# Removal of unused names from a three-phase ViT kernel: dtype constants, a link constant, selection-phase semaphores, and a parameter of the feed-forward weighting step

A Trainium2 kernel in raw Bass, reviewed for correctness before it was run.

## The reference

~~~python
import numpy as np
import jax
import jax.numpy as jnp
def _softmax(x, axis=-1):
    return jax.nn.softmax(x, axis=axis)
def _gelu(x):
    return jax.nn.gelu(x, approximate=True)
def _silu(x):
    return jax.nn.silu(x)
def _sigmoid(x):
    return jax.nn.sigmoid(x)
def _layernorm(x, axis=-1, eps=1e-5):
    m = jnp.mean(x, axis=axis, keepdims=True)
    v = jnp.var(x, axis=axis, keepdims=True)
    return (x - m) / jnp.sqrt(v + eps)
def _scatter_add(tgt, idx, src, axis=0):
    return tgt.at[idx].add(src)
def _segment_sum(src, seg, n):
    return jax.ops.segment_sum(src, seg, n)
kernel_name = 'mk_vit_tower_cls_d1_tok_img256_0c0ded'
def setup_inputs(seed: int = 0):
    np.random.seed(seed)
    _w = jnp.asarray
    def _rec_inputs():
        import jax
        import jax.numpy as jnp
        _rk = jax.random.key(seed)
        x = (-0.000209053 + 0.999977 * jax.random.normal(jax.random.fold_in(_rk, 1), (16, 256, 56, 56), jnp.float32))
        cls_tok = 0.02 * jax.random.normal(jax.random.fold_in(_rk, 5), (1, 1, 256), jnp.float32)
        return x, cls_tok
    x, cls_tok = _rec_inputs()
    def _L0_tok_setup():
        import jax, jax.numpy as jnp
        import numpy as np
        B, EMB, HT, WD = (32, 256, 56, 56)
        NH, WS, SHIFTED = (8, 4, True)
        def _rel_indices(ws):
            coords = np.array([[i, j] for i in range(ws) for j in range(ws)])
            rel = coords[None, :, :] - coords[:, None, :] + ws - 1
            return jnp.asarray(rel)
        def _shift_masks(ws):
            m = np.zeros((ws * ws, ws * ws), np.float32)
            s = ws * (ws // 2)
            m[-s:, :-s] = -np.inf
            m[:-s, -s:] = -np.inf
            col = m.reshape(ws, ws, ws, ws).transpose(1, 0, 3, 2).reshape(ws * ws, ws * ws)
            return (jnp.asarray(m), jnp.asarray(col))
        key = jax.random.key(seed)
        ks = jax.random.split(key, 6)
        x = jax.random.normal(ks[0], (B, EMB, HT, WD), jnp.float32)
        s = 1.0 / np.sqrt(EMB)
        w1 = jax.random.uniform(ks[1], (3 * EMB, EMB), jnp.float32, -s, s)
        b1 = jax.random.uniform(ks[2], (3 * EMB,), jnp.float32, -s, s)
        w2 = jax.random.uniform(ks[3], (EMB, EMB), jnp.float32, -s, s)
        b2 = jax.random.uniform(ks[4], (EMB,), jnp.float32, -s, s)
        pos_emb = jax.random.normal(ks[5], (2 * WS - 1, 2 * WS - 1), jnp.float32)
        return {'x': x, 'w1': w1, 'b1': b1, 'w2': w2, 'b2': b2, 'pos_emb': pos_emb}
    _L0_tok_all = _L0_tok_setup()
    _L0_tok_in = {k: v for k, v in _L0_tok_all.items() if k in ('w1', 'b1', 'w2', 'b2', 'pos_emb', )}
    del _L0_tok_all
    def _L0_attn_setup():
        import jax, jax.numpy as jnp
        import numpy as np
        DIM = 256
        HEADS = 4
        DIM_HEAD = 32
        NUM_MEM = 4
        HIDDEN = HEADS * DIM_HEAD
        SCALE = DIM_HEAD ** (-0.5)
        def rmsnorm(x, g):
            n = jnp.linalg.norm(x, axis=-1, keepdims=True)
            return x / jnp.maximum(n, 1e-12) * g * x.shape[-1] ** 0.5
        key = jax.random.key(seed)
        ks = jax.random.split(key, 8)
        B, N = (4, 16384)
        return {'x': jax.random.normal(ks[0], (B, N, DIM), jnp.float32), 't': jax.random.normal(ks[1], (B,), jnp.float32), 'w_qkv': jax.random.normal(ks[2], (DIM, 3 * HIDDEN), jnp.float32) * 0.02, 'mem_kv': jax.random.normal(ks[3], (2, HEADS, DIM_HEAD, NUM_MEM), jnp.float32), 'w_out': jax.random.normal(ks[4], (HIDDEN, DIM), jnp.float32) * 0.02, 'b_out': jnp.zeros((DIM,), jnp.float32), 'g_out': jnp.ones((DIM,), jnp.float32), 'g_pre': jnp.ones((DIM,), jnp.float32)}
    _L0_attn_all = _L0_attn_setup()
    _L0_attn_in = {k: v for k, v in _L0_attn_all.items() if k in ('t', 'w_qkv', 'mem_kv', 'w_out', 'b_out', 'g_out', 'g_pre', )}
    del _L0_attn_all
    def _L0_ffn_setup():
        import jax, jax.numpy as jnp
        import numpy as np
        B, S, D = (8, 4096, 256)
        H = 4 * D
        CAPACITY = 0.5
        key = jax.random.key(seed)
        ks = jax.random.split(key, 6)
        x = jax.random.normal(ks[0], (B, S, D), dtype=jnp.float32)
        attention_mask = jnp.zeros((B, 1, 1, S), dtype=jnp.float32)
        wr = jax.random.normal(ks[1], (D, 1), dtype=jnp.float32) * 0.02
        br = jnp.zeros((1,), dtype=jnp.float32)
        w1 = jax.random.normal(ks[2], (D, H), dtype=jnp.float32) * 0.02
        b1 = jnp.zeros((H,), dtype=jnp.float32)
        w2 = jax.random.normal(ks[3], (H, D), dtype=jnp.float32) * 0.02
        b2 = jnp.zeros((D,), dtype=jnp.float32)
        return {'x': x, 'attention_mask': attention_mask, 'wr': wr, 'br': br, 'w1': w1, 'b1': b1, 'w2': w2, 'b2': b2}
    _L0_ffn_all = _L0_ffn_setup()
    _L0_ffn_in = {k: v for k, v in _L0_ffn_all.items() if k in ('attention_mask', 'wr', 'br', 'w1', 'b1', 'w2', 'b2', )}
    del _L0_ffn_all
    return {
        "x": x,
        "cls_tok": cls_tok,
        "L0_tok_w1": _L0_tok_in["w1"],
        "L0_tok_b1": _L0_tok_in["b1"],
        "L0_tok_w2": _L0_tok_in["w2"],
        "L0_tok_b2": _L0_tok_in["b2"],
        "L0_tok_pos_emb": _L0_tok_in["pos_emb"],
        "L0_attn_t": _L0_attn_in["t"],
        "L0_attn_w_qkv": _L0_attn_in["w_qkv"],
        "L0_attn_mem_kv": _L0_attn_in["mem_kv"],
        "L0_attn_w_out": _L0_attn_in["w_out"],
        "L0_attn_b_out": _L0_attn_in["b_out"],
        "L0_attn_g_out": _L0_attn_in["g_out"],
        "L0_attn_g_pre": _L0_attn_in["g_pre"],
        "L0_ffn_attention_mask": _L0_ffn_in["attention_mask"],
        "L0_ffn_wr": _L0_ffn_in["wr"],
        "L0_ffn_br": _L0_ffn_in["br"],
        "L0_ffn_w1": _L0_ffn_in["w1"],
        "L0_ffn_b1": _L0_ffn_in["b1"],
        "L0_ffn_w2": _L0_ffn_in["w2"],
        "L0_ffn_b2": _L0_ffn_in["b2"],
    }
def reference(x, cls_tok, L0_tok_w1, L0_tok_b1, L0_tok_w2, L0_tok_b2, L0_tok_pos_emb, L0_attn_t, L0_attn_w_qkv, L0_attn_mem_kv, L0_attn_w_out, L0_attn_b_out, L0_attn_g_out, L0_attn_g_pre, L0_ffn_attention_mask, L0_ffn_wr, L0_ffn_br, L0_ffn_w1, L0_ffn_b1, L0_ffn_w2, L0_ffn_b2):
    import jax
    import jax.numpy as jnp
    def _L0_tok_ref(x, w1, b1, w2, b2, pos_emb):
        import jax, jax.numpy as jnp
        import numpy as np
        B, EMB, HT, WD = (32, 256, 56, 56)
        NH, WS, SHIFTED = (8, 4, True)
        def _rel_indices(ws):
            coords = np.array([[i, j] for i in range(ws) for j in range(ws)])
            rel = coords[None, :, :] - coords[:, None, :] + ws - 1
            return jnp.asarray(rel)
        def _shift_masks(ws):
            m = np.zeros((ws * ws, ws * ws), np.float32)
            s = ws * (ws // 2)
            m[-s:, :-s] = -np.inf
            m[:-s, -s:] = -np.inf
            col = m.reshape(ws, ws, ws, ws).transpose(1, 0, 3, 2).reshape(ws * ws, ws * ws)
            return (jnp.asarray(m), jnp.asarray(col))
        b, c, ht, wd = x.shape
        ws, nh = (WS, NH)
        e = c // nh
        xt = x.reshape(b, c, ht * wd).transpose(0, 2, 1)
        qkv = xt @ w1.T + b1
        qkv = qkv.reshape(b, ht, wd, c, 3)
        if SHIFTED:
            qkv = jnp.roll(qkv, (-ws // 2, -ws // 2), axis=(1, 2))
        Wh, Ww = (ht // ws, wd // ws)
        qkv = qkv.reshape(b, Wh, ws, Ww, ws, e, nh, 3)
        qkv = qkv.transpose(0, 6, 1, 3, 2, 4, 5, 7).reshape(b, nh, Wh, Ww, ws * ws, e, 3)
        Q, K, V = (qkv[..., 0], qkv[..., 1], qkv[..., 2])
        scale = jnp.sqrt(jnp.float32(c / nh))
        wei = jnp.einsum('bhijpe,bhijqe->bhijpq', Q, K) / scale
        rel = _rel_indices(ws)
        wei = wei + pos_emb[rel[..., 0], rel[..., 1]]
        if SHIFTED:
            row_mask, col_mask = _shift_masks(ws)
            wei = wei.at[:, :, -1, :].add(row_mask)
            wei = wei.at[:, :, :, -1].add(col_mask)
        attn = jax.nn.softmax(wei, axis=-1)
        out = jnp.einsum('bhijpq,bhijqe->bhijpe', attn, V)
        out = out.reshape(b, nh, Wh, Ww, ws, ws, e)
        out = out.transpose(0, 2, 4, 3, 5, 1, 6).reshape(b, ht, wd, nh * e)
        out = out.reshape(b, ht * wd, c)
        return out @ w2.T + b2
    def _L0_attn_ref(x, t, w_qkv, mem_kv, w_out, b_out, g_out, g_pre):
        import jax, jax.numpy as jnp
        import numpy as np
        DIM = 256
        HEADS = 4
        DIM_HEAD = 32
        NUM_MEM = 4
        HIDDEN = HEADS * DIM_HEAD
        SCALE = DIM_HEAD ** (-0.5)
        def rmsnorm(x, g):
            n = jnp.linalg.norm(x, axis=-1, keepdims=True)
            return x / jnp.maximum(n, 1e-12) * g * x.shape[-1] ** 0.5
        b, n, c = x.shape
        xn = rmsnorm(x, g_pre)
        qkv = xn @ w_qkv
        q, k, v = jnp.split(qkv, 3, axis=-1)
        def to_heads(z):
            return z.reshape(b, n, HEADS, DIM_HEAD).transpose(0, 2, 3, 1)
        q, k, v = map(to_heads, (q, k, v))
        mk = jnp.broadcast_to(mem_kv[0], (b, HEADS, DIM_HEAD, NUM_MEM))
        mv = jnp.broadcast_to(mem_kv[1], (b, HEADS, DIM_HEAD, NUM_MEM))
        k = jnp.concatenate([mk, k], axis=-1)
        v = jnp.concatenate([mv, v], axis=-1)
        q = jax.nn.softmax(q, axis=-2) * SCALE
        k = jax.nn.softmax(k, axis=-1)
        context = jnp.einsum('bhdn,bhen->bhde', k, v)
        out = jnp.einsum('bhde,bhdn->bhen', context, q)
        out = out.transpose(0, 3, 1, 2).reshape(b, n, HIDDEN)
        out = rmsnorm(out @ w_out + b_out, g_out)
        return out + x
    def _L0_ffn_ref(x, attention_mask, wr, br, w1, b1, w2, b2):
        import jax, jax.numpy as jnp
        import numpy as np
        B, S, D = (8, 4096, 256)
        H = 4 * D
        CAPACITY = 0.5
        b, s, d = x.shape
        weights = (jnp.einsum('bsd,do->bso', x, wr) + br)[..., 0]
        k = max(1, int(CAPACITY * s))
        kk = k - 1 if k > 1 else 1
        _, idx = jax.lax.top_k(weights, k)
        sel_idx = idx[:, :kk]
        sel = jnp.take_along_axis(x, sel_idx[:, :, None], axis=1)
        h = jax.nn.gelu(jnp.einsum('bkd,dh->bkh', sel, w1) + b1)
        y = jnp.einsum('bkh,hd->bkd', h, w2) + b2
        w_sel = jnp.take_along_axis(weights, sel_idx, axis=1)
        y = y * w_sel[..., None]
        batch_idx = jnp.arange(b)[:, None]
        processed = jnp.zeros_like(x).at[batch_idx, sel_idx].set(y)
        return processed + x
    h = _L0_tok_ref(x, L0_tok_w1, L0_tok_b1, L0_tok_w2, L0_tok_b2, L0_tok_pos_emb)
    h = jnp.concatenate([jnp.broadcast_to(cls_tok, (h.shape[0], 1, h.shape[2])), h], axis=1)
    h = h + _L0_attn_ref(_layernorm(h, axis=-1), L0_attn_t, L0_attn_w_qkv, L0_attn_mem_kv, L0_attn_w_out, L0_attn_b_out, L0_attn_g_out, L0_attn_g_pre)
    h = h + _L0_ffn_ref(_layernorm(h, axis=-1), L0_ffn_attention_mask, L0_ffn_wr, L0_ffn_br, L0_ffn_w1, L0_ffn_b1, L0_ffn_w2, L0_ffn_b2)
    return h
_drawn_inputs = setup_inputs
def setup_inputs(seed=0):
    import zlib
    import numpy as np
    out = dict(_drawn_inputs(seed))
    spreads = {'L0_attn_b_out': (0.0, 0.1),
     'L0_attn_g_out': (1.0, 0.2),
     'L0_attn_g_pre': (1.0, 0.6),
     'L0_ffn_b1': (0.0, 0.8),
     'L0_ffn_b2': (0.0, 0.8)}
    factors = {'cls_tok': 4.689,
     'L0_attn_mem_kv': 8.0,
     'L0_ffn_wr': 4.847,
     'L0_ffn_w1': 7.271,
     'L0_ffn_w2': 6.7}
    for name, (base, spread) in spreads.items():
        noise = np.random.default_rng([zlib.crc32(name.encode()), seed]).standard_normal(out[name].shape)
        drawn = base * np.exp(spread * noise) if base else spread * noise
        out[name] = jnp.asarray(drawn.astype(out[name].dtype))
    for name, factor in factors.items():
        out[name] = (out[name] * factor).astype(out[name].dtype)
    return out
~~~

## The kernel before

This version passed the check below.

Parts that the change does not touch are left out, as marked.

~~~python
from contextlib import ExitStack
import concourse.bass as bass
from concourse import mybir
from concourse.bass import ds
ALU = mybir.AluOpType
ACT = mybir.ActivationFunctionType
F32 = mybir.dt.float32
BF16 = mybir.dt.bfloat16
FP16 = mybir.dt.float16
F32R = mybir.dt.float32r
I32 = mybir.dt.int32
AX = mybir.AxisListType.X
NB, C, HT, WD = 16, 256, 56, 56
WS, NH, E = 4, 8, 32
NWR = HT // WS
STEP = WS * WD
NTOK = HT * WD + 1
BLK = 32
NJ = STEP // BLK
TT = STEP // 2
KC = C // 128
NS = NB * NWR
HID, NMEM = 128, 4
KCOL = NTOK + NMEM
FF = 1024
NHB = FF // 128
KK = int(0.5 * NTOK) - 1
NSEL = NB * KK
NPAIR = (NSEL + 255) // 256
SLOTS = NPAIR * 2
SEG = 400
LASTROW = NTOK - 7 * SEG
EPS = 1e-5
TINY2 = 1e-12 ** 2 / C
NEG = -1e30
ISC = float(1.0 / (E ** 0.5))
QSC = float(E ** -0.5)
OUTLAG = 3 + NWR
RING = 17
CR = 4
def link(eng, ins, sem, value):
    ins.then_inc(sem, 1)
    eng.wait_ge(sem, value)
def pool_waits(nc, dot, n):
    nc.gpsimd.tensor_tensor(dot[:, n:n + 1], dot[:, 0:1], dot[:, 0:1], ALU.add)
def upper_part(nc, high, x):
    return nc.vector.tensor_copy(high, x)
def lower_part(nc, low, x, high):
    return nc.vector.tensor_tensor(low, x, high.bitcast(F32), ALU.subtract)
def split_matmul(nc, out, stationary, moving, start, stop):
    (sh, sl), (mh, ml) = stationary, moving
    nc.tensor.matmul(out, sh, mh, start=start, stop=False)
    nc.tensor.matmul(out, sh, ml, start=False, stop=False)
    return nc.tensor.matmul(out, sl, mh, start=False, stop=stop)
def schedule(eng, body):
    stages = ("proj", "attn", "mix", "lin", "tq")
# ... lines 57 to 72 left out
    with eng.Fori(2, NB - 1) as b:
        base = eng.snap(b * NWR)
        with eng.Fori(6, NWR - 1, 2) as i:
            F = eng.snap(base + i)
# ... lines 77 to 92 left out
def attention_program(nc, A):
    out, x2d, wd, clsd = A["out"], A["x2d"], A["wd"], A["clsd"]
    with ExitStack() as ctx:
        def sb(name, shape, dt=F32):
            return ctx.enter_context(nc.sbuf_tensor(name, shape, dt))
        bank = [ctx.enter_context(nc.psum_tensor(f"bank{n}", [128, 512], F32)) for n in range(8)]
# ... lines 99 to 110 left out
        sc = sb("sc", [128, 2 * NJ, BLK]); scs = sb("scs", [128, 2 * NJ, BLK])
        pr = sb("pr", [128, 2 * NJ, BLK]); prn = sb("prn", [128, 2 * NJ, BLK])
        smx = sb("smx", [128, 2 * NJ]); ssm = sb("ssm", [128, 2 * NJ]); srec = sb("srec", [128, 2 * NJ])
        pT = sb("pT", [128, 2, 2 * NJ, BLK])
# ... lines 115 to 123 left out
        kT = sb("kT", [128, KCOL]); kcst = sb("kcst", [128, 1 + NMEM])
        vst = sb("vst", [TT, 2 * NWR + 1, HID]); kN = sb("kN", [TT, 2, 4 * 128])
        kmx = sb("kmx", [128, 2]); nkmx = sb("nkmx", [128, 1]); ksum = sb("ksum", [128, 1]); krc = sb("krc", [128, 1])
        ctxT = sb("ctxT", [128, 128]); Mw = sb("Mw", [128, C]); Mq = sb("Mq", [128, C]); boq = sb("boq", [128, C])
        qch = sb("qch", [128, 2, STEP], F32R); qcl = sb("qcl", [128, 2, STEP], F32R)
        w2h = sb("tw2h", [128, KC, C], F32R); w2l = sb("tw2l", [128, KC, C], F32R)
        wlh = sb("wlh", [128, KC, 256], F32R); wll = sb("wll", [128, KC, 256], F32R)
        xnh = sb("xnh", [128, KC, STEP], F32R); xnl = sb("xnl", [128, KC, STEP], F32R)
        oh = sb("oh", [128, 2, STEP], F32R); ol = sb("ol", [128, 2, STEP], F32R)
        Mh = sb("Mh", [128, C], F32R); Ml = sb("Ml", [128, C], F32R)
        ob = sb("ob", [TT, 2, C]); osq = sb("osq", [TT, 2, C]); oss = sb("oss", [TT, 2])
        onr = sb("onr", [TT, 2]); ors = sb("ors", [TT, 2]); v2 = sb("v2", [TT, 2]); ou = sb("ou", [TT, 2, C])
        h2 = sb("h2", [TT, 2, C]); bst2 = sb("bst2", [TT, 2, 6]); mv2 = sb("mv2", [TT, 2, 2]); r2 = sb("r2", [TT, 2])
        x2 = sb("x2", [TT, 2, 2, C]); bs = sb("bs", [TT, 2, 2, C]); wj = sb("wj", [TT, 2, C])
        ws0 = sb("ws0", [TT, 2]); wsv = sb("wsv", [TT, 2, 2])
        clsq = sb("clsq", [128, 1]); clso = sb("clso", [1, 2, C]); pdot = sb("pdot", [1, 8]); vdot = sb("vdot", [1, 4])
        clss = sb("clss", [TT, C]); clsr = sb("clsr", [TT, C])
        S = {}
        steps = dict(tensor="q_ps k_ps v_ps sc_ps pv_ps w2_ps tx_ps lin_ps lk_ps tq_ps o2_ps".split(),
                     scalar="qb k_lin sm_e o_t xnt q_cp v_cp k_cp qm_e q_t o2_q s1_d".split(),
                     vector="vb sm_a sm_s sm_p sm_t h_a ln_v v2_d ln_s xn_d qm_s qm_d u_d x2_d w_dn".split(),
                     gpsimd="ln_p or_p r2_p qc_h qc_d xl_d ol_d h2_d bs_d".split())
        for n in sum(steps.values(), []) + ("or_c x_ld0 x_ld1 w_ld ini sm_c ln_c qm_c o2_c st_d0 st_d1 ctx_m ctx_e ctx_t "
                                            "ctx_n ctx_ps ctx_c ctx_x ctx_mp ctx_mw cls_ps cls_c cls_st kc_d "
                                            "bv_d bv_p set_d set_p set_a set_g tbl_d fin_x fin_p fin_ld fin_d fin_a fin_st").split():
            S[n] = ctx.enter_context(nc.semaphore(n))
        def at(eng, name, s):
            eng.wait_ge(S[name], s + (1 + CR))
        x_ld, st_d = (S["x_ld0"], S["x_ld1"]), (S["st_d0"], S["st_d1"])
        def stored(eng, e, s):
            eng.wait_ge(st_d[e], (s - e) * 24 + 48)
        def credit(eng, who):
            for n in steps[who]:
                eng.sem_inc(S[n], CR)
        loads = [(w1T, "w1T"), (b1c, "b1c"), (w2T, "w2T"), (b2r, "b2r"), (posr, "posr"), (tbl, "mask"),
                 (ident, "ident"), (gpre, "gpre"), (wlin, "wlin"), (wout, "wout"), (hmask, "hmask"),
                 (bor, "bor"), (gor, "gor"), (wrr, "wrr"), (brr, "brr"), (clsr, "clsr")]
        W_ALL = 16 * (len(loads) + 3)
        LN_LINKS = 12
        def layer_norm_1(h, par, lnk, done, powered, free):
            for t in range(2):
                ins = nc.vector.bn_stats(bst[:, t, :], h[:, t, :])
            lnk(ins, 1)
            nc.vector.tensor_copy(vdot[:, 1:2], vdot[:, 0:1])
            for t in range(2):
                ins = nc.vector.bn_aggr(mv[:, t, :], bst[:, t, :])
            lnk(ins, 2)
            mean, var = mv[:, :, 0], mv[:, :, 1]
            lnk(nc.vector.tensor_scalar(pwi[:, 0:2], var, EPS, None, ALU.add), 3)
            lnk(nc.vector.reciprocal(rcv[:], pwi[:, 0:2]), 4)
            nc.vector.scalar_tensor_tensor(out=pwi[:, 2:4], in0=var, scalar=TINY2 * EPS, in1=rcv[:],
                                           op0=ALU.max, op1=ALU.mult).then_inc(*done("ln_v"))
            powered()
            nc.vector.tensor_scalar(asc[:, par, :], pwo[:, 0:2], 1.0, None, ALU.add)
            nc.vector.scalar_tensor_tensor(out=nmr[:, par, :], in0=mean, scalar=-1.0, in1=pwo[:, 0:2],
                                           op0=ALU.mult, op1=ALU.mult).then_inc(*done("ln_s"))
            lnk(nc.vector.tensor_tensor(gsc[:], pwo[:, 0:2], pwo[:, 2:4], ALU.mult), 5)
            free()
            for t in range(2):
                ins = nc.vector.tensor_scalar(xn[:, t, :], h[:, t, :], mv[:, t, 0:1], gsc[:, t:t + 1],
                                              ALU.subtract, ALU.mult)
            ins.then_inc(*done("xn_d"))
        def group(ap):
            return ap[:].rearrange("p (g o) -> p g o", o=1).broadcast_to([ap.shape[0], ap.shape[1], 32])
        def transpose_xn(pe):
            for t in range(2):
                for k in range(KC):
                    ins = nc.tensor.transpose(P_T[:, k * STEP + t * TT:k * STEP + (t + 1) * TT],
                                              xn[:, t, k * 128:(k + 1) * 128], ident[0:TT, 0:TT])
            return ins
        def lin_qv(pe):
            for t in range(2):
                for k in range(KC):
                    ins = split_matmul(nc, P_LIN[0:TT, t * 256:(t + 1) * 256],
                                       [x[:, k, t * TT:(t + 1) * TT] for x in (xnh, xnl)],
                                       [w[:, k, :] for w in (wlh, wll)], k == 0, k == KC - 1)
            return ins
# ... lines 201 to 297 left out
        with nc.Block() as block:
            @block.sync
            def _(sp):
# ... lines 301 to 304 left out
                def body(F, b, i, e, on):
# ... lines 306 to 317 left out
                    if "fin" in on:
# ... lines 319 to 324 left out
                        sp.dma_start(w1d[ds(w0, STEP)]
                                     .rearrange("(t p) -> p t", p=TT), wsv[:, e, :],
                                     allow_slow_non_contiguous=True).then_inc(st_d[e], 16)
                schedule(sp, body)
                for e in range(2):
# ... lines 330 to 382 left out
            def _(act):
                def body(F, b, i, e, on):
# ... lines 385 to 418 left out
                    if "attn" in on:
                        s = F - 1
                        at(act, "sm_s", s)
                        at(act, "sm_p", s - 1)
                        nc.scalar.activation(pr[:], scs[:], ACT.Exp).then_inc(S["sm_e"], 1)
                    if "mix" in on:
                        s = F - 2
# ... lines 426 to 481 left out
            def _(pe):
# ... lines 483 to 489 left out
                def scores(e, m):
                    for n in range(m * NJ, (m + 1) * NJ):
                        ins = nc.tensor.matmul(P_SC[:, n * BLK:(n + 1) * BLK],
                                               qblk[:, e, n, :, :].rearrange("p h q -> p (h q)"),
                                               klin[:, e, m, (n - m * NJ) * BLK:(n - m * NJ + 1) * BLK],
                                               start=True, stop=True)
                    return ins
                def attend(e, m):
                    for n in range(m * NJ, (m + 1) * NJ):
                        ins = nc.tensor.matmul(P_PV[:, n * BLK:(n + 1) * BLK],
                                               vblk[:, e, n, :, :].rearrange("p h q -> p (h q)"),
                                               pT[:, e, n, :], start=True, stop=True)
                    return ins
                def mix(F, on):
# ... lines 504 to 513 left out
                def body(F, b, i, e, on):
# ... lines 515 to 547 left out
                    if "ctx" in on:
# ... lines 549 to 554 left out
                        def turn(g):
                            if g >= 2:
                                pe.wait_ge(S["ctx_n"], b * 8 - 8 + g - 1)
                            P = P_LK if g % 2 else P_K
# ... lines 559 to 585 left out
                    if "ctx" in on:
                        pe.wait_ge(S["ctx_x"], b)
                        nc.tensor.matmul(P_LK[:, 0:C], ctxT[:], wout[:], start=True, stop=True).then_inc(S["ctx_mp"], 1)
                    if "ctx" in on:
                        mix(F, on)
                        pe.wait_ge(S["ctx_mw"], b)
                        nc.tensor.matmul(P_LK[0:1, 0:C], clsq[:], Mw[:], start=True, stop=True).then_inc(S["cls_ps"], 1)
                    if "out" in on:
                        s = F - OUTLAG
# ... lines 595 to 599 left out
                        for t in range(2):
                            ins = split_matmul(nc, P_K[0:TT, t * C:(t + 1) * C],
                                               [q[:, e, t * TT:(t + 1) * TT] for q in (qch, qcl)],
                                               [Mh[:], Ml[:]], True, True)
                        ins.then_inc(S["o2_ps"], 1)
                    if "lin" in on:
# ... lines 606 to 619 left out
            def _(dve):
# ... lines 621 to 645 left out
                def body(F, b, i, e, on):
# ... lines 647 to 686 left out
                    if "attn" in on:
                        s, p = F - 1, 1 - e
                        at(dve, "sm_e", s)
                        link(dve, nc.vector.tensor_reduce(ssm[:], pr[:], AX, ALU.add), S["sm_c"], s * 3 + 2)
                        link(dve, nc.vector.reciprocal(srec[:], ssm[:]), S["sm_c"], s * 3 + 3)
                        nc.vector.tensor_tensor(prn[:], pr[:], group(srec), ALU.mult).then_inc(S["sm_p"], 1)
                        at(dve, "sm_p", s)
                        at(dve, "pv_ps", s - 2)
# ... lines 695 to 753 left out
        G = NB
        with nc.Block() as block:
            @block.sync
            def _(sp):
# ... lines 758 to 760 left out
                sp.dma_start(x2d[:, 0, :], x2[0:G, 0, 0, :]).then_inc(S["fin_st"], 16)
                sp.dma_start(wd[:, 0:1], wsv[0:G, 0, 0:1], allow_slow_non_contiguous=True)\
                    .then_inc(S["fin_st"], 16)
                sp.wait_ge(S["fin_st"], 48)
# ... lines 765 to 786 left out
                lnk(nc.vector.scalar_tensor_tensor(out=ou[0:G, 0, :], in0=ob[0:G, 1, :], scalar=ors[0:G, 0:1],
                                                   in1=gor[0:G], op0=ALU.mult, op1=ALU.mult))
                lnk(nc.vector.tensor_tensor(h2[0:G, 0, :], ou[0:G, 0, :], clss[0:G], ALU.add))
                lnk(nc.vector.bn_stats(bst2[0:G, 0, :], h2[0:G, 0, :]))
                lnk(nc.vector.bn_aggr(mv2[0:G, 0, :], bst2[0:G, 0, :]))
                lnk(nc.vector.tensor_scalar(v2[0:G, 0:1], mv2[0:G, 0, 1:2], EPS, None, ALU.add))
                dve.wait_ge(S["fin_p"], 2)
                nc.vector.tensor_scalar(x2[0:G, 0, 0, :], h2[0:G, 0, :], mv2[0:G, 0, 0:1], r2[0:G, 0:1],
                                        ALU.subtract, ALU.mult).then_inc(S["fin_x"], 1)
                dve.wait_ge(S["fin_x"], 1)
                nc.vector.tensor_tensor(bs[0:G, 0, 0, :], h2[0:G, 0, :], x2[0:G, 0, 0, :], ALU.add)
                nc.vector.tensor_tensor_reduce(wj[0:G, 0, :], x2[0:G, 0, 0, :], wrr[0:G, :], 1.0, 0.0, ALU.mult,
                                               ALU.add, ws0[0:G, 0:1]).then_inc(S["fin_x"], 1)
                dve.wait_ge(S["fin_x"], 2)
                nc.vector.tensor_scalar(wsv[0:G, 0, 0:1], ws0[0:G, 0:1], brr[0:G, 0:1], None, ALU.add)\
                    .then_inc(S["fin_d"], 1)
def select_program(nc, A, ctx):
    wd = A["wd"]
    def sb(name, shape, dt=F32):
        return ctx.enter_context(nc.sbuf_tensor(name, shape, dt))
    ids = sb("ids", [128, SLOTS], I32)
    with ExitStack() as tmp:
        def tb(name, shape, dt=F32):
            return tmp.enter_context(nc.sbuf_tensor(name, shape, dt))
        wt = tb("wt", [128, SEG]); same = tb("same", [128, 128]); before = tb("before", [128, 128])
        allb = tb("allb", [128, 128]); iot = tb("iot", [128, SLOTS])
        idf = tb("idf", [128, SEG])
        bits = tb("bits", [128, 32], I32); u = tb("u", [128, 1], I32); cand = tb("cand", [128, 1], I32)
        msk = tb("msk", [128, 1], I32); thr = tb("thr", [128, 1], I32); okm = tb("okm", [128, 1], I32)
        cnt = tb("cnt", [128, 1]); junk = tb("junk", [128, SEG]); ones = tb("ones", [128, SEG]); zer = tb("zer", [128, SEG])
        gt = tb("gt", [128, SEG]); eq = tb("eq", [128, SEG]); esc = tb("esc", [128, SEG]); seleq = tb("seleq", [128, SEG])
        sel = tb("sel", [128, SEG]); psc = tb("psc", [128, SEG]); pos = tb("pos", [128, SEG]); poi = tb("poi", [128, SEG], I32)
        pdi = tb("pdi", [128, SEG], I32); pmi = tb("pmi", [128, SEG], I32); pdf = tb("pdf", [128, SEG]); pmf = tb("pmf", [128, SEG])
        room = tb("room", [128, 1]); room1 = tb("room1", [128, 1])
        UN = 4
        onL = tb("onL", [128, UN, 128]); onR = tb("onR", [128, UN, SLOTS])
        P_C = tmp.enter_context(nc.psum_tensor("p_cnt", [128, 512], F32))
        P_L = tmp.enter_context(nc.psum_tensor("p_list", [128, 512], F32))
        S = {n: tmp.enter_context(nc.semaphore("sel_" + n)) for n in "ld c cn cp n r rd pr prd l0 l mm lst".split()}
        loads = [(wt, wd.rearrange("b (s f) -> (b s) f", s=8)), (same, A["same"]), (before, A["before"]), (allb, A["allb"]),
                 (iot, A["iota"]), (idf, A["idf"]), (bits, A["bits"])]
        thf = thr[:].bitcast(F32)
        with nc.Block() as block:
            @block.sync
            def _(sp):
                for dst, src in loads:
                    sp.dma_start(dst[:], src).then_inc(S["ld"], 16)
                sp.wait_ge(S["ld"], 16 * len(loads))
            @block.vector
            def _(dve):
                dve.wait_ge(S["ld"], 16 * len(loads))
                PER = 5
                def lnk(ins, v):
                    link(dve, ins, S["c"], v)
                def threshold(key, v):
                    lnk(nc.vector.tensor_scalar(msk[:], key[:], 31, -1, ALU.arith_shift_right, ALU.bitwise_xor), v + 1)
                    lnk(nc.vector.scalar_tensor_tensor(out=thr[:], in0=msk[:], scalar=-2147483648, in1=key[:],
                                                       op0=ALU.bitwise_or, op1=ALU.bitwise_xor), v + 2)
                nc.vector.memset(u[:], 0)
                nc.vector.memset(ones[:], 1.0)
                lnk(nc.vector.memset(zer[:], 0.0), 1)
                with dve.Fori(0, 31, 2) as r2:
                    for k in range(2):
                        r = r2 + k
                        v = r * PER + 1
                        bit = bits[:, ds(r, 1)]
                        lnk(nc.vector.tensor_tensor(cand[:], u[:], bit, ALU.bitwise_or), v + 1)
                        threshold(cand, v + 1)
                        nc.vector.scalar_tensor_tensor(out=junk[:], in0=wt[:], scalar=thf[:, 0:1], in1=ones[:],
                                                       op0=ALU.is_ge, op1=ALU.mult, accum_out=cnt[:])\
                            .then_inc(S["cn"], 1)
                        dve.wait_ge(S["cp"], r + 1)
                        lnk(nc.vector.tensor_scalar(okm[:], P_C[:, 0:1], float(KK), -1.0, ALU.is_ge, ALU.mult), v + 4)
                        lnk(nc.vector.scalar_tensor_tensor(out=u[:], in0=okm[:], scalar=bit, in1=u[:],
                                                           op0=ALU.bitwise_and, op1=ALU.bitwise_or), v + 5)
                v = 32 * PER + 1
                threshold(u, v)
                nc.vector.scalar_tensor_tensor(out=gt[:], in0=wt[:], scalar=thf[:, 0:1], in1=ones[:], op0=ALU.is_gt,
                                               op1=ALU.mult, accum_out=cnt[:]).then_inc(S["cn"], 1)
                lnk(nc.vector.tensor_scalar(eq[:], wt[:], thf[:, 0:1], None, ALU.is_equal), v + 3)
                nc.vector.tensor_tensor_scan(esc[:], eq[:], zer[:], 0.0, ALU.add, ALU.add).then_inc(S["cn"], 1)
                dve.wait_ge(S["cp"], 34)
                lnk(nc.vector.tensor_scalar(room[:], P_C[:, 0:1], -1.0, float(KK), ALU.mult, ALU.add), v + 4)
                lnk(nc.vector.tensor_tensor(room1[:], room[:], P_C[:, 1:2], ALU.subtract), v + 5)
                lnk(nc.vector.scalar_tensor_tensor(out=seleq[:], in0=esc[:], scalar=room1[:, 0:1], in1=eq[:],
                                                   op0=ALU.is_le, op1=ALU.mult), v + 6)
                lnk(nc.vector.tensor_tensor(sel[:], gt[:], seleq[:], ALU.add), v + 7)
                nc.vector.tensor_tensor_scan(psc[:], sel[:], zer[:], 0.0, ALU.add, ALU.add).then_inc(S["cn"], 1)
                dve.wait_ge(S["cp"], 35)
                lnk(nc.vector.tensor_copy(room[:], P_C[:, 2:3]), v + 8)
                lnk(nc.vector.scalar_tensor_tensor(out=pos[:], in0=psc[:], scalar=room[:, 0:1], in1=sel[:],
# ... lines 878 to 883 left out
                with dve.Fori(0, SEG - UN + 1, UN) as f:
                    for q in range(UN):
                        dve.wait_ge(S["mm"], f + q + 1)
                        nc.vector.tensor_scalar(onL[:, q, :], iot[:, 0:128], pmf[:, ds(f + q, 1)], idf[:, ds(f + q, 1)],
                                                ALU.is_equal, ALU.mult)
                        nc.vector.tensor_scalar(onR[:, q, :], iot[:], pdf[:, ds(f + q, 1)], None, ALU.is_equal)\
                            .then_inc(S["l"], 1)
                dve.wait_ge(S["mm"], SEG + UN)
                lnk(nc.vector.tensor_copy(ids[:], P_L[:, 0:SLOTS]), v + 13)
            @block.tensor
            def _(pe):
                pe.wait_ge(S["ld"], 16 * len(loads))
                pe.sem_inc(S["mm"], UN)
                with pe.Fori(0, 32) as r:
                    pe.wait_ge(S["cn"], r + 1)
                    nc.tensor.matmul(P_C[:, 0:1], same[:], cnt[:], start=True, stop=True).then_inc(S["cp"], 1)
                pe.wait_ge(S["cn"], 33)
                nc.tensor.matmul(P_C[:, 0:1], same[:], cnt[:], start=True, stop=True).then_inc(S["cp"], 1)
                pe.wait_ge(S["cn"], 34)
                nc.tensor.matmul(P_C[:, 1:2], before[:], esc[:, SEG - 1:SEG], start=True, stop=True).then_inc(S["cp"], 1)
                pe.wait_ge(S["cn"], 35)
                nc.tensor.matmul(P_C[:, 2:3], allb[:], psc[:, SEG - 1:SEG], start=True, stop=True).then_inc(S["cp"], 1)
                def add(q, v, start, stop):
                    pe.wait_ge(S["l"], v)
                    return nc.tensor.matmul(P_L[:, 0:SLOTS], onL[:, q, :], onR[:, q, :],
                                            start=start, stop=stop).then_inc(S["mm"], 1)
                add(0, 1, True, False)
                for q in range(1, UN):
                    add(q, q + 1, False, False)
                with pe.Fori(UN, SEG - 2 * UN + 1, UN) as f:
                    for q in range(UN):
                        add(q, f + q + 1, False, False)
                for q in range(UN):
                    add(q, SEG - UN + q + 1, False, q == UN - 1)
    return ids
def feed_forward_program(nc, A, ids):
    with ExitStack() as ctx:
        def sb(name, shape, dt=F32):
            return ctx.enter_context(nc.sbuf_tensor(name, shape, dt))
# ... lines 923 to 931 left out
        P_X = ctx.enter_context(nc.psum_tensor("p_x", [128, 512], F32))
        P_H = [ctx.enter_context(nc.psum_tensor(f"p_h{n}", [128, 512], F32)) for n in range(4)]
        P_Y = [ctx.enter_context(nc.psum_tensor(f"p_y{n}", [128, 512], F32)) for n in range(2)]
        S = {n: ctx.enter_context(nc.semaphore("ff_" + n)) for n in
             "dot ld ix g0 g1 xt xu xc h0 h1 h2 h3 e hu hs y ya ym wc w ws s0 s1".split()}
        g, st = (S["g0"], S["g1"]), (S["s0"], S["s1"])
        loads = [(w1, "fw1"), (b1, "fb1"), (w2, "fw2"), (b2, "fb2"), (wr, "wrr"), (br, "brr"), (idn, "ident")]
        LAST = NSEL - (NPAIR * 256 - 128)
        out_rows, x2_rows = A["out_rows"], A["x2d"].rearrange("b n c -> (b n) c")
        def pairs(eng, body):
            for p in range(2):
                body(p, p, False)
            with eng.Fori(2, NPAIR - 3, 2) as p:
                body(p, 0, False)
                body(p + 1, 1, False)
            body(NPAIR - 2, 0, False)
            body(NPAIR - 1, 1, True)
        with nc.Block() as block:
            @block.sync
            def _(sp):
                for dst, name in loads:
                    sp.dma_start(dst[:], A[name]).then_inc(S["ld"], 16)
                sp.wait_ge(S["ld"], 16 * len(loads))
            @block.gpsimd
            def _(pool):
                def index(p, q):
                    pool_waits(nc, pdot, 4)
                    nc.gpsimd.tensor_copy(ix[:, q, :], ids[:, ds(p * 2, 2)]).then_inc(S["ix"], 1)
                def rows(last, t):
                    return LAST if last and t == 1 else 128
                def gather(p, e, q, last):
                    pool.wait_ge(S["ix"], p + 1)
                    pool.wait_ge(S["xt"], p + 1)
                    pool.wait_ge(S["w"], p + 1)
                    pool_waits(nc, pdot, 5)
                    for t in range(2):
                        r = rows(last, t)
                        nc.gpsimd.indirect_dma_start(
                            out=xg[0:r, e, t, :], out_offset=None, in_=x2_rows,
                            in_offset=bass.IndirectOffsetOnAxis(ap=ix[0:r, q, t:t + 1], axis=0)).then_inc(g[e], 16)
                def scatter(p, e, q, last):
                    pool.wait_ge(S["ym"], p + 1)
                    pool_waits(nc, pdot, 6 + q)
                    for t in range(2):
                        r = rows(last, t)
                        nc.gpsimd.indirect_dma_start(
                            out=out_rows, out_offset=bass.IndirectOffsetOnAxis(ap=ix[0:r, q, t:t + 1], axis=0),
                            in_=ym[0:r, e, t, :], in_offset=None, compute_op=ALU.add).then_inc(st[e], 16)
                nc.gpsimd.memset(pdot[:], 0.0).then_inc(S["dot"], 1)
                pool.wait_ge(S["dot"], 1)
                def step(p, e, q, last):
                    index(p, q)
                    gather(p, e, q, last)
                    scatter(p - 3, 1 - e, (q + 1) % 4, False)
                for p in range(3):
                    index(p, p)
                    gather(p, p % 2, p, False)
                step(3, 1, 3, False)
                with pool.Fori(4, NPAIR - 5, 4) as p:
                    for k in range(4):
                        pool.wait_ge(st[k % 2], (p + (k - k % 2)) * 16 - 32)
                        step(p + k, k % 2, k, False)
                for p in range(NPAIR - NPAIR % 4, NPAIR):
                    pool.wait_ge(st[p % 2], (p - p % 2) * 16 - 32)
                    step(p, p % 2, p % 4, p == NPAIR - 1)
                for p in range(NPAIR - 3, NPAIR):
                    scatter(p, p % 2, p % 4, p == NPAIR - 1)
                for e in range(2):
                    pool.wait_ge(st[e], 32 * (NPAIR // 2))
            @block.tensor
            def _(pe):
# ... lines 1003 to 1021 left out
                def down(p, e):
# ... lines 1023 to 1029 left out
                    ins.then_inc(S["y"], 1)
                pe.wait_ge(S["ld"], 16 * len(loads))
                pe.wait_ge(S["ws"], 4)
                pe.sem_inc(S["xt"], 2)
# ... lines 1034 to 1039 left out
                down(0, 0)
                with pe.Fori(2, NPAIR - 3, 2) as p:
                    for e in range(2):
                        up(p + e, e)
                        turn(p + e + 1, 1 - e)
                        down(p + e - 1, 1 - e)
                up(NPAIR - 2, 0)
                turn(NPAIR - 1, 1)
                down(NPAIR - 3, 1)
                up(NPAIR - 1, 1)
                down(NPAIR - 2, 0)
                down(NPAIR - 1, 1)
            @block.scalar
            def _(act):
                act.wait_ge(S["ld"], 16 * len(loads))
                act.sem_inc(S["e"], 8)
                def body(p, e, last):
                    for n in range(4):
                        act.wait_ge(S["hs"], (p + 1) * 4 + n + 1)
# ... lines 1059 to 1065 left out
            @block.vector
            def _(dve):
                dve.wait_ge(S["ld"], 16 * len(loads))
                dve.sem_inc(S["xc"], 2)
                dve.sem_inc(S["ya"], 2)
                dve.sem_inc(S["w"], 2)
                dve.sem_inc(S["wc"], 2)
                dve.sem_inc(S["hs"], 8)
                for n, (high, low, w) in enumerate(((w1h, w1l, w1), (w2h, w2l, w2))):
                    high, low, w = (x[:].rearrange("p k f -> p (k f)") for x in (high, low, w))
                    upper_part(nc, high, w).then_inc(S["ws"], 1)
                    dve.wait_ge(S["ws"], 2 * n + 1)
                    lower_part(nc, low, w, high).then_inc(S["ws"], 1)
                def turned(p, e):
                    dve.wait_ge(S["xt"], p + 3)
                    dve.wait_ge(S["h3"], p - 1) if not isinstance(p, int) or p >= 2 else None
                    high, low = (x[:, e].rearrange("p k t -> p (k t)") for x in (xh, xl))
                    upper_part(nc, high, P_X[:]).then_inc(S["xu"], 1)
                    dve.wait_ge(S["xu"], p + 1)
                    lower_part(nc, low, P_X[:], high).then_inc(S["xc"], 1)
                def hidden(p, e):
                    dve.wait_ge(S["y"], p + 1)
                    for n in range(4):
                        high, low, x = (h[:, 2 * n:2 * n + 2, :].rearrange("p h t -> p (h t)")
                                        for h in (hh[:, e], hl[:, e], hT))
                        dve.wait_ge(S["e"], (p + 2) * 4 + n + 1)
                        upper_part(nc, high, x).then_inc(S["hu"], 1)
                        dve.wait_ge(S["hu"], p * 4 + n + 1)
                        lower_part(nc, low, x, high).then_inc(S["hs"], 1)
                def weigh(p, e):
                    dve.wait_ge(g[e], (p - e) * 16 + 32)
                    dve.wait_ge(S["wc"], p + 2)
                    for t in range(2):
                        ins = nc.vector.tensor_tensor_reduce(wsj[:, t, :], xg[:, e, t, :], wr[:], 1.0, 0.0, ALU.mult,
                                                             ALU.add, wg[:, t:t + 1])
                    ins.then_inc(S["w"], 1)
                    dve.wait_ge(S["w"], p + 3)
                    nc.vector.tensor_scalar(wgb[:, e, :], wg[:], br[:, 0:1], None, ALU.add).then_inc(S["wc"], 1)
                def second(p, e, last):
                    dve.wait_ge(S["y"], p + 3)
                    nc.vector.tensor_tensor(yb[:, e], P_Y[e][:].rearrange("p (t c) -> p t c", t=2),
                                            b2[:].rearrange("p (o c) -> p o c", o=1).broadcast_to([128, 2, C]), ALU.add)\
                        .then_inc(S["ya"], 1)
                    dve.wait_ge(S["ya"], p + 3)
                    dve.wait_ge(S["wc"], p + 3)
                    dve.wait_ge(st[e], (p - e) * 16 + 0) if not isinstance(p, int) or p >= 2 else None
                    for t in range(2):
                        ins = nc.vector.tensor_scalar(ym[:, e, t, :], yb[:, e, t, :], wgb[:, e, t:t + 1], None, ALU.mult)
                    ins.then_inc(S["ym"], 1)
                turned(0, 0)
                weigh(0, 0)
                hidden(0, 0)
                turned(1, 1)
                weigh(1, 1)
                hidden(1, 1)
                turned(2, 0)
                second(0, 0, False)
                weigh(2, 0)
                with dve.Fori(2, NPAIR - 3, 2) as p:
                    for e in range(2):
                        hidden(p + e, e)
                        turned(p + e + 1, 1 - e)
                        second(p + e - 1, 1 - e, False)
                        weigh(p + e + 1, 1 - e)
                hidden(NPAIR - 2, 0)
                turned(NPAIR - 1, 1)
                second(NPAIR - 3, 1, False)
                weigh(NPAIR - 1, 1)
                hidden(NPAIR - 1, 1)
                second(NPAIR - 2, 0, False)
                second(NPAIR - 1, 1, True)
def lay_out(inputs):
    import numpy as np
    f = {n: np.asarray(a) for n, a in inputs.items()}
    x = np.concatenate([f["x"][:, :, WS // 2:], f["x"][:, :, :WS // 2]], axis=2)
    x = np.concatenate([x[:, :, :, WS // 2:], x[:, :, :, :WS // 2]], axis=3)
    x = x.reshape(NB, KC, 128, NWR, WS, NWR, WS).transpose(0, 3, 2, 1, 5, 4, 6).reshape(NS, 128, KC, STEP)
    xw = np.concatenate([x, x[:1]], axis=0)
    w1 = f["L0_tok_w1"].reshape(E, NH, 3, C).transpose(2, 1, 0, 3).reshape(6, 128, C)
    b1 = f["L0_tok_b1"].reshape(E, NH, 3).transpose(2, 1, 0).reshape(6, 128)
    tok = np.arange(BLK)
    win, row, col = tok // 16, tok % 16 // WS, tok % WS
    pos = f["L0_tok_pos_emb"][row[None, :] - row[:, None] + WS - 1, col[None, :] - col[:, None] + WS - 1]
    other = win[:, None] != win[None, :]
    half = WS // 2
    rows = (row[:, None] >= half) != (row[None, :] >= half)
    cols = (col[:, None] >= half) != (col[None, :] >= half)
    mask = np.zeros((2, NJ, BLK, BLK), np.float32)
    mask[:, :, other] = NEG
    mask[1, :, rows] = NEG
    edge = cols & (win[:, None] == 1) & (win[None, :] == 1)
    mask[:, NJ - 1, edge] = NEG
    mask = np.broadcast_to(mask.transpose(2, 0, 1, 3)[None], (4, BLK, 2, NJ, BLK)).reshape(128, 2, STEP)
    posr = np.broadcast_to(pos[None, :, None, :], (4, BLK, NJ, BLK)).reshape(128, STEP)
    q, k, v = np.split(f["L0_attn_w_qkv"], 3, axis=1)
    wlin = np.concatenate([q, v, k], axis=1).reshape(KC, 128, 3 * HID).transpose(1, 0, 2)
    def rep(a, n=128):
        return np.broadcast_to(a.reshape(1, -1), (n, a.size))
    part = np.arange(128)
    mk, mvv = f["L0_attn_mem_kv"]
    tokid = (part // 8 * NTOK + part % 8 * SEG)[:, None] + np.arange(SEG)[None, :]
    tokid = np.where(np.arange(SEG)[None, :] + (part % 8 * SEG)[:, None] < NTOK, tokid, 0)
    return {
        "xw": xw, "w1T": w1.transpose(2, 0, 1).reshape(KC, 128, 6, 128).transpose(1, 0, 2, 3), "b1c": b1.T,
        "w2T": f["L0_tok_w2"].T.reshape(KC, 128, C).transpose(1, 0, 2), "b2r": rep(f["L0_tok_b2"]),
        "posr": posr, "mask": mask, "ident": np.eye(128, dtype=np.float32),
        "gpre": f["L0_attn_g_pre"].reshape(KC, 128).T, "wlin": wlin, "wout": f["L0_attn_w_out"],
        "hmask": (part[:, None] // 32 == part[None, :] // 32).astype(np.float32),
        "bor": rep(f["L0_attn_b_out"]), "gor": rep(f["L0_attn_g_out"]), "wrr": rep(f["L0_ffn_wr"]),
# ... lines 1175 to 1186 left out
def kernel(**inputs):
    import numpy as np
    import concourse.bacc as bacc
    from concourse.bass_utils import run_bass_kernel_spmd
    nc = bacc.Bacc("TRN2", target_bir_lowering=False, num_devices=1)
    arrays, A = {}, {}
    for name, a in lay_out(inputs).items():
        a = np.ascontiguousarray(a)
        arrays[f"in_{name}"] = a
        A[name] = nc.dram_tensor(f"in_{name}", a.shape, mybir.dt.from_np(a.dtype), kind="ExternalInput").ap()
    A["out"] = nc.dram_tensor("out_h", (NB, NTOK, C), F32, kind="ExternalOutput").ap()
    A["out_rows"] = A["out"].rearrange("b n c -> (b n) c")
    A["x2d"] = nc.dram_tensor("x2_scratch", (NB, NTOK, C), F32).ap()
    A["wd"] = nc.dram_tensor("w_scratch", (NB, 8 * SEG), F32).ap()
    A["clsd"] = nc.dram_tensor("cls_scratch", (NB, C), F32).ap()
# ... lines 1202 to 1208 left out
~~~

## The change

The change tidies a kernel that already runs attention, top-k selection and the routed feed-forward as three programs. It drops the dtype aliases `BF16` and `FP16`, the constant `LN_LINKS`, and the selection semaphores that no instruction uses. It also drops the `last` argument of the vector engine's `second`, whose body is the same for the last pair. The instruction streams and tile layouts are meant to stay as they were, with fewer semaphores reserved.

~~~diff
--- before.py
+++ after.py
@@ -4,10 +4,8 @@
 from concourse.bass import ds
 ALU = mybir.AluOpType
 ACT = mybir.ActivationFunctionType
 F32 = mybir.dt.float32
-BF16 = mybir.dt.bfloat16
-FP16 = mybir.dt.float16
 F32R = mybir.dt.float32r
 I32 = mybir.dt.int32
 AX = mybir.AxisListType.X
 NB, C, HT, WD = 16, 256, 56, 56
@@ -158,9 +156,8 @@
         loads = [(w1T, "w1T"), (b1c, "b1c"), (w2T, "w2T"), (b2r, "b2r"), (posr, "posr"), (tbl, "mask"),
                  (ident, "ident"), (gpre, "gpre"), (wlin, "wlin"), (wout, "wout"), (hmask, "hmask"),
                  (bor, "bor"), (gor, "gor"), (wrr, "wrr"), (brr, "brr"), (clsr, "clsr")]
         W_ALL = 16 * (len(loads) + 3)
-        LN_LINKS = 12
         def layer_norm_1(h, par, lnk, done, powered, free):
             for t in range(2):
                 ins = nc.vector.bn_stats(bst[:, t, :], h[:, t, :])
             lnk(ins, 1)
@@ -821,9 +818,9 @@
         UN = 4
         onL = tb("onL", [128, UN, 128]); onR = tb("onR", [128, UN, SLOTS])
         P_C = tmp.enter_context(nc.psum_tensor("p_cnt", [128, 512], F32))
         P_L = tmp.enter_context(nc.psum_tensor("p_list", [128, 512], F32))
-        S = {n: tmp.enter_context(nc.semaphore("sel_" + n)) for n in "ld c cn cp n r rd pr prd l0 l mm lst".split()}
+        S = {n: tmp.enter_context(nc.semaphore("sel_" + n)) for n in "ld c cn cp l mm".split()}
         loads = [(wt, wd.rearrange("b (s f) -> (b s) f", s=8)), (same, A["same"]), (before, A["before"]), (allb, A["allb"]),
                  (iot, A["iota"]), (idf, A["idf"]), (bits, A["bits"])]
         thf = thr[:].bitcast(F32)
         with nc.Block() as block:
@@ -1100,9 +1097,9 @@
                                                              ALU.add, wg[:, t:t + 1])
                     ins.then_inc(S["w"], 1)
                     dve.wait_ge(S["w"], p + 3)
                     nc.vector.tensor_scalar(wgb[:, e, :], wg[:], br[:, 0:1], None, ALU.add).then_inc(S["wc"], 1)
-                def second(p, e, last):
+                def second(p, e):
                     dve.wait_ge(S["y"], p + 3)
                     nc.vector.tensor_tensor(yb[:, e], P_Y[e][:].rearrange("p (t c) -> p t c", t=2),
                                             b2[:].rearrange("p (o c) -> p o c", o=1).broadcast_to([128, 2, C]), ALU.add)\
                         .then_inc(S["ya"], 1)
@@ -1118,23 +1115,23 @@
                 turned(1, 1)
                 weigh(1, 1)
                 hidden(1, 1)
                 turned(2, 0)
-                second(0, 0, False)
+                second(0, 0)
                 weigh(2, 0)
                 with dve.Fori(2, NPAIR - 3, 2) as p:
                     for e in range(2):
                         hidden(p + e, e)
                         turned(p + e + 1, 1 - e)
-                        second(p + e - 1, 1 - e, False)
+                        second(p + e - 1, 1 - e)
                         weigh(p + e + 1, 1 - e)
                 hidden(NPAIR - 2, 0)
                 turned(NPAIR - 1, 1)
-                second(NPAIR - 3, 1, False)
+                second(NPAIR - 3, 1)
                 weigh(NPAIR - 1, 1)
                 hidden(NPAIR - 1, 1)
-                second(NPAIR - 2, 0, False)
-                second(NPAIR - 1, 1, True)
+                second(NPAIR - 2, 0)
+                second(NPAIR - 1, 1)
 def lay_out(inputs):
     import numpy as np
     f = {n: np.asarray(a) for n, a in inputs.items()}
     x = np.concatenate([f["x"][:, :, WS // 2:], f["x"][:, :, :WS // 2]], axis=2)
~~~

## The check

The check is the build for the chip, then a run in the instruction-level simulator with its race detector on. The run must end, and the outputs must be finite and agree with the reference within bounds. The ways it can end:

A. it passes
B. a data race: two accesses to the same memory (SBUF, PSUM or DRAM) that nothing orders, a PSUM bank conflict among them
C. a semaphore race: a wait that different increments can meet, or an increment or clear that is not ordered with a wait and can change what the wait sees
D. deadlock or hang: instructions wait on each other for ever, whether the build finds the cycle, the simulator stops, or the run times out
E. NaN or inf turns up in an output or on the way
F. wrong values: finite, but they differ from the reference by more than the check allows
G. a read of memory that was never written or still holds another tile's data, or an access out of bounds
H. the build refuses the kernel: no space, an operand or instruction that the hardware rules do not allow, or a check of the builder such as low-precision accumulation
I. the chip stops the program with an error

## The review, before the run

The edit touches no instruction, operand or tile. It can fail in three ways: a deleted name still has a user, a call no longer matches its signature, or the new semaphore numbering disturbs a later program.

**Selection semaphores (`n r rd pr prd l0 lst` removed).** The visible code indexes `S` only with `ld`, `c`, `cn`, `cp`, `l` and `mm`, and all six remain. The six are consistent on their own:
- `ld`: seven loads of 16 each, against waits of `16 * len(loads)` = 112.
- `cn`: 32 threshold trips, then `gt`, `esc` and `psc`, which makes 35. The tensor engine waits for `r + 1`, 33, 34 and 35.
- `cp`: 32 + 1 + 1 + 1 = 35, against waits of `r + 1`, 34 and 35.
- `l`: `Fori(0, SEG - UN + 1, UN)` is 100 trips of 4, so 400. The last `add` waits for `SEG - UN + q + 1`, which reaches 400.
- `mm`: `pe.sem_inc(S["mm"], UN)` gives 4. The adds are 4 + 98·4 + 4 = 400. The total of 404 equals the wait on `SEG + UN`.
- `c`: 1 + 32·5 = 161, then links v+1 to v+8 are visible and v+13 closes the program.

Six lines are hidden between v+8 and v+13. They must finish the `pos` statement as v+9 and supply v+10 to v+12. Converting to integer, taking quotient and remainder, and converting both back to float fits that room exactly. A use of a removed semaphore there is unlikely, because no other engine in this block touches one.

**Renumbering.** `l` and `mm` move to earlier places in the allocation order. The feed-forward program allocates its own semaphores after `tmp` closes. If numbers are reused, the earlier version already shared numbers between these programs, for instance the selection's `c` with the feed-forward's `ld`. A residue of 174 there would have satisfied the feed-forward wait for 112 too early, so the passing version shows that reuse is clean. If numbers are not reused, fewer are consumed. At the end of the selection block every final count of the six has been waited for, so no increment is in flight when they are released.

**`second(p, e)`.** The whole body is visible and never reads `last`. All five call sites are changed: `second(0, 0)`, the loop call, and those for `NPAIR - 3`, `NPAIR - 2` and `NPAIR - 1`. With NPAIR = 98, the loop runs p = 2 to 94 and weights pairs 1 to 94. The static calls cover 0, 95, 96 and 97, so no pair is lost or repeated.

The waits are unchanged: `ya` starts at 2, and the wait for `p + 3` follows increment p + 1. The `st[e]` wait `(p - e) * 16` counts 32 for each earlier pair of that parity. The short last tile (112 rows) is handled in `gather` and `scatter`, whose own `last` is kept. Rows past 112 of that tile hold data of an earlier pair, as before.

**`LN_LINKS`.** `layer_norm_1` numbers its links 1 to 5 by literal, and the softmax uses the literal `s * 3`. A stride of 12 over five increments would have left waits unreachable unless seven more links shared that counter, so the constant looks stale.

**`BF16`, `FP16`.** Every visible split tile is `F32R`, and `lower_part` bitcasts its high half to F32. `pT`, the other operand of `vblk`, is F32. No visible tile is 16-bit. A hidden use would raise a NameError during construction.

**Safe by being unchanged.** SBUF and PSUM allocation, DMA shapes, PSUM start and stop flags, and numerics are those of the passing version.

The place that deserves the least trust is the hidden tile declarations and hidden vector-engine lines, where a deleted name could still be used. The counts above leave little room for one.

Chances: A 95%, B 0.5%, C 1%, D 0.5%, E 0.2%, F 0.5%, G 0.2%, H 2%, I 0.1%.
Forecast: A

## The result

The version passed the check.

## Which parts matter

Each of these was run through the same check:

- the change without its part at lines 8 to 9 (from `BF16 = mybir.dt.bfloat16`) of the kernel before: passed the check
- the change without its part at lines 162 to 162 (from `LN_LINKS = 12`) of the kernel before: passed the check
- the change without its part at lines 825 to 825 (from `S = {n: tmp.enter_context(nc.semaphore("sel_" + n)) for n in "ld c cn `) of the kernel before: passed the check

## Why

**The edit deletes names; no printed hunk alters an instruction's operands.** It could fail only if a deleted name still had a user on an executed path, if a call and its definition disagreed, or if the shorter semaphore list disturbed something. The build and run passed, so every line Python executed found its names and arguments. This also covers the left-out lines on those paths. A branch never taken is not covered.

**The semaphore list is the riskiest part.** `S` in the selection program now holds only `"ld c cn cp l mm"`, and each printed index into it is one of these six. A remaining `S["rd"]` or `S["lst"]` would have raised a KeyError while the kernel was being constructed (not run).

The six still balance:
- `ld` receives seven loads of 16, and the sync, vector and tensor engines each wait for `16 * len(loads)` = 112.
- `cn` reaches 35: 32 rounds of the bit loop, then `gt`, `esc` and `psc`. The tensor engine waits for at most 35.
- `cp` reaches 35 in the same way, and the last vector wait is `dve.wait_ge(S["cp"], 35)`.
- `l` gets 100 trips × 4 = 400. The last `add` waits for `SEG - UN + q + 1`, at most 400.
- `mm` starts at 4 through `pe.sem_inc(S["mm"], UN)` and gains 4 + 98 × 4 + 4 = 400. The 404 meets `dve.wait_ge(S["mm"], SEG + UN)`.
- `c` is last waited on at 32 × 5 + 1 + 13 = 174, by the link at `v + 13`. The link numbers between v+8 and v+13 fall in left-out lines, so this count is printed only in part.

Dropping one of the six instead, for example `cp`, would have failed at its first use (not run). The list was also run in its old form with the rest of the change kept, and that passed. So the kernel passes with thirteen selection semaphores and with six.

**Numbering.** If semaphores are handed out in list order and reused after `tmp` closes, `l` and `mm` move from places 10 and 11 (counted from 0) to 4 and 5. The feed-forward names at those places are `g1` and `xt`, where before they were `h2` and `h3`. A leftover 400 in `g1` would satisfy early waits such as `dve.wait_ge(g[e], (p - e) * 16 + 32)`. Either no such reuse happens or the values are cleared first, or the run would be expected to show it. The evidence does not say which.

**`second(p, e)`.** Its body uses `p` and `e` and nowhere reads `last`, and all five call sites lost the third argument. With NPAIR = 98 the loop takes p = 2, 4, …, 94, so `second(p + e - 1, 1 - e)` covers pairs 1 to 94. The static calls cover 0, 95, 96 and 97. The 112-row last tile is handled by `rows(last, t)` in `gather` and `scatter`, which keep their own `last`. One call left with three arguments would have been a TypeError at construction (not run). This part was not run separately.

**Constants.** `layer_norm_1` writes its link numbers as literals 1 to 5, and its printed body does not use `LN_LINKS`. No printed tile uses `BF16` or `FP16`. Restoring either deletion alone also passed, so neither decides the outcome.

## On a chip

The printed hunks leave the instructions alone, so by the code a chip run faces the same open questions as the earlier version, apart from which semaphore numbers are used. No chip run is shown for either version, so nothing shown settles whether numbers used again on the chip start from zero.

## The review in hindsight

The forecast was right. The deciding step was listing the kept names against every visible use, together with reading the whole body of `second` and all five calls. The counts of the six semaphores are the same in both versions, so they bear on the edit only through the values left behind.

One step was weaker than it looked. For reuse the review took "the selection's `c` with the feed-forward's `ld`" and concluded that "the passing version shows that reuse is clean". Under list-order allocation that pair sits at place 1 in both versions, so the edit does not change it. The pairs that do change are `l` with `g1` and `mm` with `xt`, with final values 400 and 404, and these were not worked out. The general argument holds only if numbers are reused between these programs at all, which the evidence does not show, and if clearing treats all numbers alike.

## What to carry to other kernels

When a cleanup deletes names, check each one against every use, and check that each changed signature agrees with all its calls. When it shortens a semaphore list, recount the kept ones to their final waits, and ask which later program would take the numbers that moved. Work through the pairings the edit changes, not those that stay the same. Here each of the three parts tried separately could be put back without changing the result.
